# A change to a kernel

A Trainium2 kernel in raw Bass. Each change is traced through the code before it is run; then its result is given, and at the end why.

## The inputs

From the reference program:

~~~python
kernel_name = 'mk_conv_preact_d2_conv_nchw128_3c73a5'
~~~

The reference program's inputs, by name, type and shape:

~~~text
x: float32 [8, 128, 256, 256]
L0_conv_theta_s: float32 [128, 2]
L0_conv_w_dw: float32 [128]
L0_conv_w_pw: float32 [128, 128]
L1_conv_w_c1: float32 [128, 512]
L1_conv_b_c1: float32 [128]
L1_conv_bn1_g: float32 [128]
L1_conv_bn1_b: float32 [128]
L1_conv_dw_w: float32 [128, 1, 3, 3]
L1_conv_dw_b: float32 [128]
L1_conv_gn_g: float32 [128]
L1_conv_gn_b: float32 [128]
L1_conv_pw1_w: float32 [128, 128]
L1_conv_pw1_b: float32 [128]
L1_conv_pw2_w: float32 [128, 128]
L1_conv_pw2_b: float32 [128]
L1_conv_w_c2: float32 [512, 128]
L1_conv_b_c2: float32 [512]
L1_conv_bn2_g: float32 [512]
L1_conv_bn2_b: float32 [512]
~~~

## The kernel

This version passes the check below. Parts that the changes do not touch are left out, as marked.

~~~python
from contextlib import ExitStack
import concourse.bass as bass
from concourse import mybir
F32 = mybir.dt.float32
BF16 = mybir.dt.bfloat16
ALU = mybir.AluOpType
ACT = mybir.ActivationFunctionType
P = 128
B, H, W = 8, 256, 256
HH, HW = H // 2, W // 2
G = 4
BANK = 512
ROWS = 8
CH = ROWS * W
NCH = H // ROWS
SLOTS = 4
NG = NCH // SLOTS
HC = CH // 4
# ... lines 19 to 26 stand in the diff
assert HC == BANK and NCH % SLOTS == 0 and TILE == 2 * BANK
def preact_kernel(nc, x, theta_s, w_dw, w_pwT, w_c1T, b_c1, bn1_g, bn1_b, dw_w, dw_b, gn_g, gn_b,
                  pw1_wT, pw1_b, pw2_wT, pw2_b, w_c2T, b_c2, bn2_g, bn2_b, out):
    x1_dram = nc.dram_tensor("x1_dram", (B * NCH, P, CH), F32, kind="Internal").ap()
    y1_dram = nc.dram_tensor("y1_dram", (B * NT, P, TILE), F32, kind="Internal").ap()
    h2_dram = nc.dram_tensor("h2_dram", (B * NT, P, TILE), F32, kind="Internal").ap()
    with ExitStack() as ctx:
        def sb(name, shape, dt=F32):
            return ctx.enter_context(nc.sbuf_tensor(name, shape, dt))
        def sem(name):
            return ctx.enter_context(nc.semaphore(name))
        ident = sb("ident", [P, P])
        group_mean = sb("group_mean", [P, P])
        all_mean = sb("all_mean", [P, P])
# ... lines 41 to 48 left out
        taps = sb("taps", [P, 9])
        tap_diag = sb("tap_diag", [P, len(PE_TAPS), P])
        bdw = sb("bdw", [P, 1])
        gn = sb("gn", [P, 2])
        pw1T = sb("pw1T", [P, P])
        bpw1 = sb("bpw1", [P, 1])
        pw2T = sb("pw2T", [P, P])
        bpw2 = sb("bpw2", [P, 1])
        c2T = sb("c2T", [P, 4, P])
# ... lines 58 to 68 left out
        scale0, scale0r, q0, bias0 = (small[:, k:k + 1] for k in range(8, 12))
        pad_u = small[:, 12:13]
        q1, bias1, h_scale, h_bias = (small[:, k:k + 1] for k in range(13, 17))
        ln_scale, ln_shift, bias_pw1, h2_mean = (small[:, k:k + 1] for k in range(17, 21))
# ... lines 73 to 78 left out
        w_pw1b = sb("w_pw1b", [P, P])
        stats_x = sb("stats_x", [P, NCH * 4 * 6])
        sums_x1 = sb("sums_x1", [P, 2, NCH])
        stats_y1 = sb("stats_y1", [P, B * NCH * 6])
        stats_o = sb("stats_o", [P, NT * 2 * 6])
        gram = sb("gram", [P, P + 1])
# ... lines 85 to 87 left out
        def cut(n):
            at[0] += n
            assert at[0] <= 38500
            return arena[:, at[0] - n:at[0]]
        ring = cut((SLOTS * ROWS + 2) * W).rearrange("p (r c) -> p r c", c=W)
# ... lines 93 to 98 stand in the diff
        h_pad = cut((HH + 2) * (HW + 2)).rearrange("p (r c) -> p r c", c=HW + 2)
        o_all = cut(HH * HW).rearrange("p (r c) -> p r c", c=HW)
        y1_in = o_in = [cut(TILE) for _ in range(2)]
        a_buf = [cut(BANK) for _ in range(2)]
        h2_buf = [cut(BANK) for _ in range(2)]
        hT_buf = [cut(4 * (P + 1)).rearrange("p (k c) -> p k c", k=4) for _ in range(2)]
        at[0] = (SLOTS * ROWS + 2) * W
        h2_in = [cut(TILE) for _ in range(2)]
        g_buf = [cut(4 * HC).rearrange("p (q n) -> p q n", q=4) for _ in range(2)]
# ... lines 108 to 119 stand in the diff
        vec_ready, vec_done = sem("vec_ready"), sem("vec_done")
        shift_ready, c1_ready = sem("shift_ready"), sem("c1_ready")
# ... lines 122 to 134 stand in the diff
        hT_done, hT_ready = sem("hT_done"), sem("hT_ready")
        gram_done, gram_added = sem("gram_done"), sem("gram_added")
        c2_done, g_ready, s_done = sem("c2_done"), sem("g_ready"), sem("s_done")
        x1_stored = [sem(f"x1_stored{k}") for k in range(2)]
        y1_stored = [sem(f"y1_stored{k}") for k in range(2)]
        h2_stored = [sem(f"h2_stored{k}") for k in range(2)]
        out_stored = [sem(f"out_stored{s}") for s in range(SLOTS)]
        def nth(t, back=0):
            return t + (1 + LEAD - back)
        CONSTS = 7
        PARAMS = [(theta[:, :], theta_s), (wdw[:, :], w_dw), (pwT[:, :], w_pwT), (c1T[:, :, :], w_c1T),
                  (bc1[:, :], b_c1), (bn1[:, 0:1], bn1_g), (bn1[:, 1:2], bn1_b), (taps[:, :], dw_w),
                  (bdw[:, :], dw_b), (gn[:, 0:1], gn_g), (gn[:, 1:2], gn_b), (pw1T[:, :], pw1_wT),
                  (bpw1[:, :], pw1_b), (pw2T[:, :], pw2_wT), (bpw2[:, :], pw2_b), (c2T[:, :, :], w_c2T),
                  (bc2[:, :], b_c2), (bn2[:, 0, :], bn2_g), (bn2[:, 1, :], bn2_b)]
        def wait_alone(eng, value, *sems):
            for s_ in sems:
                eng.wait_ge(s_, value)
            eng.sem_inc(passed, 1)
        block = ctx.enter_context(nc.Block())
        @block.sync
# ... lines 156 to 202 stand in the diff
            def load_output_group(g):
                for s in range(SLOTS):
                    if s % 2 == 0:
                        sp.wait_ge(c2_done, nth(g * SLOTS + s, SLOTS - 1))
                        sp.dma_start(h2_in[s // 2], h2_dram[g * 2 + s // 2]).then_inc(h2_loaded[s // 2], 16)
                    if not isinstance(g, int):
                        sp.wait_ge(out_stored[s], g * 16)
# ... lines 210 to 217 left out
        def _(pool):
# ... lines 219 to 231 left out
            with pool.Fori(0, B) as b:
                with pool.Fori(0, NG) as g:
                    for s in range(SLOTS):
                        pool.wait_ge(out_ready, b * NCH + g * SLOTS + (s + 1))
                        pool.dma_start(out[b, :, bass.ds((g * SLOTS + s) * CH, CH)]
                                       .rearrange("p (r c) -> p r c", c=W), slot(s)).then_inc(out_stored[s], 16)
        @block.scalar
# ... lines 239 to 257 stand in the diff
                    k = s // 2
                    act.wait_ge(c1_done, nth(t))
                    if s % 2 == 0:
                        act.wait_ge(y1_stored[k], b * (16 * NG) + g * 16 + 16)
                        act.wait_ge(y1_counted, nth(t, SLOTS - 1))
                    nc.scalar.activation(y1_out[k][:, (s % 2) * HC:(s % 2 + 1) * HC], ps[:, s, :],
                                         ACT.Identity, bias=bias1).then_inc(y1_ready, 1)
                    if s % 2 == 1:
                        act.wait_ge(y1_ready, nth(t))
# ... lines 267 to 301 stand in the diff
            with act.Fori(0, B * NCH // 2) as i:
                for k in range(2):
                    act.wait_ge(c2_done, nth(i * 2 + k))
                    act.wait_ge(s_done, nth(i * 2 + k, 2))
                    for q in range(4):
                        last = nc.scalar.activation(g_buf[k][:, q, :], ps[:, 4 * k + q, :], ACT.Gelu,
                                                    bias=z_bias[:, q:q + 1], scale=z_scale[:, q:q + 1])
                    last.then_inc(g_ready, 1)
        @block.tensor
        def _(pe):
            mm = nc.tensor.matmul
            for counter in (conv_done, c1_done, dw_done, pw1_done, pw2_done, hT_done, gram_done, c2_done):
                pe.sem_inc(counter, LEAD)
            def channel_means(n, weights):
                pe.wait_ge(mom_ready, n)
                mm(ps_small[:, 0:2], weights[:, :], mom, start=True, stop=True).then_inc(gmom_ready, 1)
            def vector_product(n, weights, vec):
                pe.wait_ge(vec_ready, n)
                mm(ps_small[:, 4:5], weights, vec, start=True, stop=True).then_inc(vec_done, 1)
            def shift_group(b, g):
                for s in range(SLOTS):
# ... lines 323 to 399 stand in the diff
            mm(ps[:, 1, 0:P], h2_mean_row[:, 0, :], h2_mean_row[:, 1, :], start=True, stop=True).then_inc(cov_done, 1)
            pe.wait_ge(cov_ready, 3)
            mm(ps[:, 2, :], gram[:, 0:P], c2T[:, :, :], start=True, stop=True)
            for q in range(4):
                last = mm(ps[:, 3, q:q + 1], c2T[:, q, :], h2_mean, start=True, stop=True)
            last.then_inc(cov_done, 1)
            pe.wait_ge(cov_ready, 4)
            for q in range(4):
                last = mm(ps[:, 4, q:q + 1], cov_w[:, q, :], ones[:, 0:1], start=True, stop=True)
            last.then_inc(cov_done, 1)
            pe.wait_ge(bn2_ready, 1)
            with pe.Fori(0, B * NG) as g:
                for s in range(SLOTS):
# ... lines 413 to 415 left out
                    pe.wait_ge(g_ready, nth(g * SLOTS + s, 2))
                    for q in range(4):
                        last = mm(ps[:, 4 * k + q, :], c2T[:, q, :], h2_in[s // 2][:, k * HC:(k + 1) * HC],
                                  start=True, stop=True)
                    last.then_inc(c2_done, 1)
# ... lines 421 to 427 stand in the diff
                steps[0], steps[1] = base, 0
            def done(ins):
                steps[1] += 1
# ... lines 431 to 472 left out
            tt(c1H[:, 1, :], cov_w[:, 0, :], cov_w[:, 2, :], ALU.subtract)
            tt(c1H[:, 2, :], cov_w[:, 1, :], cov_w[:, 3, :], ALU.add)
            done(tt(c1H[:, 3, :], cov_w[:, 1, :], cov_w[:, 3, :], ALU.subtract))
            done(ts(c1H[:, :, :], c1H[:, :, :], 0.5, None, ALU.mult))
            for n, (dy, dx) in enumerate(PE_TAPS):
                ts(tap_diag[:, n, :], ident[:, :], taps[:, 3 * dy + dx:3 * dy + dx + 1], None, ALU.mult)
            nc.vector.memset(gram[:, :], 0.0).then_inc(setup_done, 1)
# ... lines 480 to 498 stand in the diff
                    op0=ALU.mult, op1=ALU.add).then_inc(u_up, 1)
# ... lines 500 to 532 stand in the diff
                    op0=ALU.mult, op1=ALU.add).then_inc(mom_ready, 1)
                normaliser(b * 2 + 1, b * 2 + 1)
                done(tt(scale0, center_w, rstd, ALU.mult))
                done(tt(scale0r, scale0, right, ALU.mult))
                done(tt(q0, wdw[:, :], rstd, ALU.mult))
                tt(q0, q0, gmom[:, 0:1], ALU.mult).then_inc(vec_ready, 1)
                ts(w_center[:, :], pwT[:, :], scale0, None, ALU.mult)
                ts(w_right[:, :], pwT[:, :], scale0r, None, ALU.mult)
                done(tt(pad_u, gmom[:, 0:1], inv_center_y, ALU.mult))
                for k in range(2):
                    for col in (0, W + 1):
                        ts(u_buf[k][:, :, col], ones[:, 0:ROWS], pad_u, None, ALU.mult)
                done(pad_row(0))
# ... lines 546 to 559 stand in the diff
                ts(mom, mom, 1.0 / (H * W), None, ALU.mult).then_inc(mom_ready, 1)
                normaliser(b * 2 + 2, b * 2 + 2)
                tt(q1, rstd, gmom[:, 0:1], ALU.mult).then_inc(vec_ready, 1)
                done(ts(w_c1b[:, :, :], c1H[:, :, :], rstd, None, ALU.mult))
                dve.wait_ge(vec_done, b * 2 + 2)
                stt(out=bias1, in0=ps_small[:, 4:5], scalar=-2.0, in1=bc1[:, :],
                    op0=ALU.mult, op1=ALU.add).then_inc(c1_ready, 1)
                with dve.Fori(0, NG) as g:
                    for s in range(SLOTS):
                        t = b * NCH + g * SLOTS + s
                        dve.wait_ge(y1_ready, nth(t))
# ... lines 571 to 576 stand in the diff
            done(nc.vector.bn_aggr(mom, stats_y1[:, :]))
            done(ts(tmp, mom[:, 1:2], 1.0, None, ALU.mult))
            root(2 * B + 1)
            done(tt(h_scale, bn1[:, 0:1], rstd, ALU.mult))
            done(tt(tmp, mom[:, 0:1], h_scale, ALU.mult))
            tt(h_bias, bn1[:, 1:2], tmp, ALU.subtract)
            for k in range(2):
                dve.wait_ge(y1_stored[k], 16 * (B * NT // 2) + 16)
            for edge in (0, HH + 1):
                nc.vector.memset(h_pad[:, edge, :], 0.0)
            for edge in (0, HW + 1):
                nc.vector.memset(h_pad[:, 1:HH + 1, edge], 0.0)
            for k in range(2):
                last = nc.vector.memset(hT_buf[k][:, :, P], 1.0)
# ... lines 591 to 626 stand in the diff
                stt(out=mom[:, 1:2], in0=mom[:, 0:1], scalar=mom[:, 0:1], in1=mom[:, 1:2],
                    op0=ALU.mult, op1=ALU.add).then_inc(mom_ready, 1)
                normaliser(b + (2 * B + 1), b + (2 * B + 2))
                done(tt(ln_scale, rstd, gn[:, 0:1], ALU.mult))
                done(stt(out=ln_shift, in0=bdw[:, :], scalar=gmom[:, 0:1], in1=ln_scale,
                         op0=ALU.subtract, op1=ALU.mult))
                tt(ln_shift, ln_shift, gn[:, 1:2], ALU.add).then_inc(vec_ready, 1)
# ... lines 634 to 652 stand in the diff
            dve.wait_ge(gram_added, nth(B * NT, 1))
            ts(h2_mean, gram[:, P:P + 1], 1.0 / count, None, ALU.mult).then_inc(cov_ready, 1)
            dve.wait_ge(cov_done, 1)
            ts(h2_mean_row[:, 0, :], ps[0:1, 0, 0:P], -1.0, None, ALU.mult)
            nc.vector.tensor_copy(h2_mean_row[:, 1, :], ps[0:1, 0, 0:P]).then_inc(cov_ready, 1)
            dve.wait_ge(cov_done, 2)
            stt(out=gram[:, 0:P], in0=gram[:, 0:P], scalar=1.0 / count, in1=ps[:, 1, 0:P],
                op0=ALU.mult, op1=ALU.add).then_inc(cov_ready, 1)
# ... lines 661 to 674 left out
            with dve.Fori(0, B * NG) as g:
                for s in range(SLOTS):
# ... lines 677 to 684 left out
                    cells = slot(s).rearrange("p (r a) c -> p a r c", a=2)
# ... lines 686 to 691 left out
                    for a in range(2):
# ... lines 693 to 695 left out
                        for e in range(2):
                            last = stt(out=pixels[:, e], in0=band, scalar=0.5 - e, in1=pixels[:, e],
# ... lines 698 to 740 left out
~~~

## The check

Each version is built for the chip and then run in the instruction-level simulator with its race detector on. The run must end, and the outputs must be finite and agree with the reference within bounds. A version can fail by a data race, a semaphore race, a deadlock, NaN or inf, wrong values, a read of memory that it has not written, or a refusal by the build. The simulator fills memory that was never written with NaN and refuses most reads of bytes that still belong to an earlier tile. The race detector takes semaphore waits and drains, with what follows from them, as order. Queue order serves between TensorE's matmuls and transposes, except in the row-tile case below; on another engine it does not order a compute instruction's write after an earlier compute instruction's read, whatever the distance. It also counts as data races, when nothing orders them, two engines on one PSUM bank and 32-partition quadrant, reads included; two matmuls from different row tiles of one tiling mode into one bank and quadrant; and two Pool instructions in which different Q7 cores both read or both write the same 16 partitions, the cores being counted from each operand's start partition. A wait on an engine's compute instruction covers its earlier compute instructions. Most reads of SBUF or PSUM bytes last written under another tensor's name are refused, padding included.

## Change 1, to the kernel above

~~~diff
--- before.py
+++ after.py
@@ -19,8 +19,10 @@
 TROWS = 8
 TILE = TROWS * HW
 NT = HH // TROWS
-PE_TAPS = [(0, 0), (0, 1), (0, 2), (1, 0)]
-DVE_TAPS = [(1, 1), (1, 2), (2, 0), (2, 1), (2, 2)]
+PE_TAPS = [(0, 0), (0, 1), (0, 2)]
+DVE_TAPS = [(1, 0), (1, 1), (1, 2), (2, 0), (2, 1), (2, 2)]
+ADDS = len(DVE_TAPS) - 1
+DW_LAG = 2
 EPS = 1e-5
 TINY = 2.0 ** -30
 LEAD = 4
@@ -93,6 +95,7 @@
         u_buf = [cut(ROWS * (W + 2)).rearrange("p (r c) -> p r c", c=W + 2) for _ in range(2)]
         v_buf = [cut(CH) for _ in range(2)]
         x1_buf = [cut(CH) for _ in range(2)]
+        ahead = [cut(CH) for _ in range(SLOTS)]
         squares = cut(CH // 2).bitcast(BF16)
         y1_out = [cut(TILE) for _ in range(2)]
         at[0] = 0
@@ -108,12 +111,15 @@
         s_buf = [cut(4 * HC).rearrange("p (q n) -> p q n", q=4) for _ in range(2)]
         ps = ctx.enter_context(nc.psum_tensor("ps", [P, 8, BANK], F32))
         ps_small = ps[:, 7, :]
+        def banks(k):
+            return ps[:, 4 * k:4 * k + 4, :].rearrange("p a n -> p (a n)")
         def slot(s, above=0, below=0):
             return ring[:, 1 + s * ROWS - above:1 + (s + 1) * ROWS + below, :]
         params_in = sem("params_in")
         passed = sem("passed")
         consts_made = sem("consts_made")
         setup_done = sem("setup_done")
+        primed = sem("primed")
         dve_step = sem("dve_step")
         mom_ready, gmom_ready = sem("mom_ready"), sem("gmom_ready")
         var_ready, std_ready = sem("var_ready"), sem("std_ready")
@@ -122,13 +128,15 @@
         bn1_ready, ln_ready, bn2_ready = sem("bn1_ready"), sem("ln_ready"), sem("bn2_ready")
         cov_ready, cov_done = sem("cov_ready"), sem("cov_done")
         slot_in = [sem(f"slot_in{s}") for s in range(SLOTS)]
-        u_up, u_done, v_done = sem("u_up"), sem("u_done"), sem("v_done")
+        ahead_in = [sem(f"ahead_in{s}") for s in range(SLOTS)]
+        u_up, v_done = sem("u_up"), sem("v_done")
         dw_acc, dw_counted = sem("dw_acc"), sem("dw_counted")
         halves_done, out_ready = sem("halves_done"), sem("out_ready")
         y1_loaded = [sem(f"y1_loaded{k}") for k in range(2)]
         h2_loaded = [sem(f"h2_loaded{k}") for k in range(2)]
         xe_loaded = [sem(f"xe_loaded{s}") for s in range(SLOTS)]
-        x_counted, conv_done, x1_ready, sq_done = sem("x_counted"), sem("conv_done"), sem("x1_ready"), sem("sq_done")
+        x_counted, x_in_psum, u_done = sem("x_counted"), sem("x_in_psum"), sem("u_done")
+        conv_done, x1_ready, sq_done = sem("conv_done"), sem("x1_ready"), sem("sq_done")
         c1_done, y1_ready, y1_counted = sem("c1_done"), sem("y1_ready"), sem("y1_counted")
         h_ready, dw_done, dw_taken = sem("h_ready"), sem("dw_done"), sem("dw_taken")
         pw1_done, a_ready, pw2_done, h2_ready = sem("pw1_done"), sem("a_ready"), sem("pw2_done"), sem("h2_ready")
@@ -156,47 +164,64 @@
         def _(sp):
             for dst, src in PARAMS:
                 sp.dma_start(dst, src).then_inc(params_in, 16)
-            def load_x(b, g, s, above=0, below=0):
+            def load_x_ahead(b, g, s):
+                sp.wait_ge(x_counted, nth(b * NCH + g * SLOTS + s, SLOTS))
+                sp.dma_start(ahead[s], x[b, :, bass.ds((g * SLOTS + s) * CH, CH)]).then_inc(ahead_in[s], 16)
+            def load_ring(b, g, s, first=False, last=False):
+                t = b * NCH + g * SLOTS + s
+                above, below = int(s == 0 and not first), int(s == SLOTS - 1 and not last)
+                wait_alone(sp, nth(t, SLOTS), x_in_psum)
+                sp.wait_ge(u_done, nth(t, SLOTS if s == SLOTS - 1 else SLOTS - 1))
                 sp.dma_start(slot(s, above, below),
                              x[b, :, bass.ds(((g * SLOTS + s) * ROWS - above) * W, (ROWS + above + below) * W)]
                              .rearrange("p (r c) -> p r c", c=W)).then_inc(slot_in[s], 16)
-            def load_shift_group(b, g, first=False, last=False):
-                for s in range(SLOTS):
-                    if first:
-                        sp.wait_ge(x_counted, nth(b * NCH + (NCH - SLOTS + s)))
-                    else:
-                        sp.wait_ge(x1_ready, nth(b * NCH + g * SLOTS + s, SLOTS))
-                    load_x(b, g, s, int(s == 0 and not first), int(s == SLOTS - 1 and not last))
-            with sp.Fori(0, B) as b:
-                wait_alone(sp, nth(b * NCH, 1), c1_done)
+            def load_group(b, g, following, first=False, last=False):
+                for s in range(SLOTS):
+                    load_ring(b, g, s, first, last)
+                    if following and not first:
+                        load_x_ahead(b + 1, g, s)
+                if following and first:
+                    sp.wait_ge(c1_done, nth(b * NCH, 1))
+                    for s in range(SLOTS):
+                        load_x_ahead(b + 1, g, s)
+            def load_image(b, following):
+                load_group(b, 0, following, first=True)
+                with sp.Fori(1, NG - 1) as g:
+                    load_group(b, g, following)
+                load_group(b, NG - 1, following, last=True)
+                wait_alone(sp, nth((b + 1 + int(following)) * NCH, 1), x_counted)
                 with sp.Fori(0, NG) as g:
                     for s in range(SLOTS):
-                        sp.wait_ge(x_counted, nth(b * NCH + g * SLOTS + s, SLOTS))
-                        load_x(b, g, s)
-                load_shift_group(b, 0, first=True)
-                with sp.Fori(1, NG - 1) as g:
-                    load_shift_group(b, g)
-                load_shift_group(b, NG - 1, last=True)
-                sp.wait_ge(x1_ready, nth(b * NCH, 1 - NCH))
-                wait_alone(sp, b * (16 * NCH // 2) + (16 * NCH // 2 + 16), *x1_stored)
-                with sp.Fori(0, NG) as g:
-                    for s in range(SLOTS):
-                        sp.wait_ge(c1_done, nth(b * NCH + g * SLOTS + s, SLOTS))
-                        sp.dma_start(slot(s), x1_dram[b * NCH + g * SLOTS + s]
-                                     .rearrange("p (r c) -> p r c", c=W)).then_inc(slot_in[s], 16)
+                        wait_alone(sp, nth(b * NCH + g * SLOTS + s, SLOTS), c1_done)
+                        sp.wait_ge(x1_stored[s % 2], b * (8 * NCH) + g * (8 * SLOTS) + (s // 2 * 16 + 32))
+                        sp.dma_start(ahead[s], x1_dram[b * NCH + g * SLOTS + s]).then_inc(ahead_in[s], 16)
+            with sp.Fori(0, NG) as g:
+                for s in range(SLOTS):
+                    load_x_ahead(0, g, s)
+            with sp.Fori(0, B - 1) as b:
+                load_image(b, following=True)
+            load_image(B - 1, following=False)
             for k in range(2):
                 sp.wait_ge(y1_stored[k], 16 * (B * NT // 2) + 16)
             sp.wait_ge(bn1_ready, 1)
-            with sp.Fori(0, B) as b:
+            def planes_step(b, i, new, old):
+                for k in range(2):
+                    j = i * 2 + k
+                    if new:
+                        sp.wait_ge(h_ready, nth(b * NT + j, 2))
+                        sp.dma_start(y1_in[k], y1_dram[b * NT + j]).then_inc(y1_loaded[k], 16)
+                    if old:
+                        for half in range(2):
+                            sp.wait_ge(h2_ready, nth((b - 1) * (2 * NT) + j * 2 + half))
+                            sp.dma_start(h2_dram[(b - 1) * NT + j, :, half * BANK:(half + 1) * BANK], h2_buf[half]
+                                         ).then_inc(h2_stored[half], 16)
+            def planes(b, new=True, old=True):
                 with sp.Fori(0, NT // 2) as i:
-                    for k in range(2):
-                        sp.wait_ge(h_ready, nth(b * NT + i * 2 + k, 2))
-                        sp.dma_start(y1_in[k], y1_dram[b * NT + i * 2 + k]).then_inc(y1_loaded[k], 16)
-                with sp.Fori(0, NT) as j:
-                    for k in range(2):
-                        sp.wait_ge(h2_ready, nth(b * (2 * NT) + j * 2 + k))
-                        sp.dma_start(h2_dram[b * NT + j, :, k * BANK:(k + 1) * BANK], h2_buf[k]
-                                     ).then_inc(h2_stored[k], 16)
+                    planes_step(b, i, new, old)
+            planes(0, old=False)
+            with sp.Fori(1, B) as b:
+                planes(b)
+            planes(B, new=False)
             for k in range(2):
                 sp.wait_ge(h2_stored[k], 16 * (B * NT) + 16)
             sp.wait_ge(bn2_ready, 1)
@@ -239,19 +264,39 @@
         def _(act):
             for stored in x1_stored + y1_stored + h2_stored:
                 act.sem_inc(stored, 16)
-            for counter in (sq_done, y1_ready, h_ready, a_ready, hT_ready, g_ready):
+            for counter in (x_in_psum, x1_ready, sq_done, y1_ready, h_ready, a_ready, hT_ready, g_ready):
                 act.sem_inc(counter, LEAD)
             def square_root(n):
                 act.wait_ge(var_ready, n)
                 nc.scalar.activation(std, var, ACT.Sqrt).then_inc(std_ready, 1)
-            def square_group(b, g):
-                for s in range(SLOTS):
-                    i = g * SLOTS + s
-                    act.wait_ge(x1_ready, nth(b * NCH + i))
-                    act.dma_start(x1_dram[b * NCH + i], x1_buf[s % 2]).then_inc(x1_stored[s % 2], 16)
-                    act.wait_ge(sq_done, nth(b * NCH + i, 1))
-                    nc.scalar.activation(squares, x1_buf[s % 2], ACT.Square,
-                                         accum_out=sums_x1[:, 1, bass.ds(i, 1)]).then_inc(sq_done, 1)
+            def put_x(b, g, s):
+                t = b * NCH + g * SLOTS + s
+                k = s % 2
+                act.wait_ge(slot_in[s], b * (16 * NG) + g * 16 + 16)
+                act.wait_ge(x1_ready, nth(t, 2))
+                nc.scalar.activation(banks(k), slot(s).rearrange("p r c -> p (r c)"), ACT.Identity,
+                                     bias=bias0).then_inc(x_in_psum, 1)
+            def take_x1(b, g, s):
+                i = g * SLOTS + s
+                t = b * NCH + i
+                k = s % 2
+                act.wait_ge(conv_done, nth(t))
+                act.wait_ge(x1_stored[k], b * (8 * NCH) + g * (8 * SLOTS) + (s // 2 * 16 + 16))
+                act.wait_ge(sq_done, nth(t, 2))
+                nc.scalar.activation(x1_buf[k], banks(k), ACT.Identity,
+                                     accum_out=sums_x1[:, 0, bass.ds(i, 1)]).then_inc(x1_ready, 1)
+                act.wait_ge(x1_ready, nth(t))
+                act.dma_start(x1_dram[t], x1_buf[k]).then_inc(x1_stored[k], 16)
+                act.wait_ge(sq_done, nth(t, 1))
+                nc.scalar.activation(squares, x1_buf[k], ACT.Square,
+                                     accum_out=sums_x1[:, 1, bass.ds(i, 1)]).then_inc(sq_done, 1)
+            def shift_group(b, g, first=False):
+                for s in range(SLOTS):
+                    put_x(b, g, s)
+                    if s:
+                        take_x1(b, g, s - 1)
+                    elif not first:
+                        take_x1(b, g - 1, SLOTS - 1)
             def y1_group(b, g):
                 for s in range(SLOTS):
                     t = b * NCH + g * SLOTS + s
@@ -267,35 +312,51 @@
                         act.dma_start(y1_dram[b * NT + g * 2 + k], y1_out[k]).then_inc(y1_stored[k], 16)
             with act.Fori(0, B) as b:
                 square_root(b * 2 + 1)
-                with act.Fori(0, NG) as g:
-                    square_group(b, g)
+                act.wait_ge(primed, b + 2)
+                shift_group(b, 0, first=True)
+                with act.Fori(1, NG) as g:
+                    shift_group(b, g)
+                take_x1(b, NG - 1, SLOTS - 1)
                 square_root(b * 2 + 2)
                 act.wait_ge(c1_ready, b + 1)
                 with act.Fori(0, NG) as g:
                     y1_group(b, g)
             square_root(2 * B + 1)
             act.wait_ge(bn1_ready, 1)
-            with act.Fori(0, B) as b:
-                act.wait_ge(h2_ready, nth(b * (2 * NT), 1))
-                with act.Fori(0, NT // 2) as i:
-                    for k in range(2):
-                        act.wait_ge(y1_loaded[k], b * (16 * NT // 2) + i * 16 + 16)
-                        nc.scalar.activation(h_pad[:, bass.ds((i * 2 + k) * TROWS + 1, TROWS), 1:HW + 1],
+            def planes_step(b, i, new, old):
+                for k in range(2):
+                    j = i * 2 + k
+                    n = (b - 1) * (2 * NT) + j * 2
+                    if old:
+                        for half in range(2):
+                            act.wait_ge(pw1_done, nth(n + half))
+                            act.wait_ge(pw2_done, nth(n + half, 2))
+                            nc.scalar.activation(a_buf[half], ps[:, half, :], ACT.Gelu,
+                                                 bias=bias_pw1).then_inc(a_ready, 1)
+                        act.wait_ge(h2_ready, nth(n + 1))
+                    if new:
+                        act.wait_ge(y1_loaded[k], b * (8 * NT) + i * 16 + 16)
+                        nc.scalar.activation(h_pad[:, bass.ds(j * TROWS + 1, TROWS), 1:HW + 1],
                                              y1_in[k].rearrange("p (r c) -> p r c", c=HW), ACT.Gelu,
                                              bias=h_bias, scale=h_scale).then_inc(h_ready, 1)
-                square_root(b + (2 * B + 2))
-                act.wait_ge(ln_ready, b + 1)
-                with act.Fori(0, NT) as j:
-                    n = b * (2 * NT) + j * 2
-                    for k in range(2):
-                        act.wait_ge(pw1_done, nth(n + k))
-                        act.wait_ge(pw2_done, nth(n + k, 2))
-                        nc.scalar.activation(a_buf[k], ps[:, k, :], ACT.Gelu, bias=bias_pw1).then_inc(a_ready, 1)
-                    for k in range(2):
-                        act.wait_ge(hT_done, nth(n + k))
-                        act.wait_ge(gram_done, nth(b * NT + j, 1))
-                        nc.scalar.activation(hT_buf[k][:, :, 0:P], ps[:, 4 + k, :].rearrange("p (k c) -> p k c", k=4),
-                                             ACT.Copy).then_inc(hT_ready, 1)
+                    if old:
+                        for half in range(2):
+                            act.wait_ge(hT_done, nth(n + half))
+                            act.wait_ge(gram_done, nth((b - 1) * NT + j, 1))
+                            nc.scalar.activation(hT_buf[half][:, :, 0:P],
+                                                 ps[:, 4 + half, :].rearrange("p (k c) -> p k c", k=4),
+                                                 ACT.Copy).then_inc(hT_ready, 1)
+            def planes(b, new=True, old=True):
+                if old:
+                    act.wait_ge(ln_ready, b)
+                with act.Fori(0, NT // 2) as i:
+                    planes_step(b, i, new, old)
+                if new:
+                    square_root(b + (2 * B + 2))
+            planes(0, old=False)
+            with act.Fori(1, B) as b:
+                planes(b)
+            planes(B, new=False)
             act.wait_ge(var_ready, 3 * B + 2)
             nc.scalar.activation(z_std[:, :], z_tmp, ACT.Sqrt).then_inc(std_ready, 1)
             act.wait_ge(bn2_ready, 1)
@@ -323,77 +384,119 @@
                     t = b * NCH + g * SLOTS + s
                     k = s % 2
                     pe.wait_ge(v_done, t + 1)
-                    pe.wait_ge(x1_ready, nth(t, 2))
+                    pe.wait_ge(x_in_psum, nth(t))
                     for r in range(4):
                         mm(ps[:, 4 * k + r, :], w_center[:, :], v_buf[k][:, r * BANK:(r + 1) * BANK],
-                           start=True, stop=False)
+                           start=False, stop=False, skip_group_check=True)
                         last = mm(ps[:, 4 * k + r, :], w_right[:, :], u_buf[k][:, 2 * r:2 * r + 2, 2:W + 2],
-                                  start=False, stop=True)
+                                  start=False, stop=True, skip_group_check=True)
                     last.then_inc(conv_done, 1)
-            def c1_group(b, g):
+            def c1_group(b, g, last_image):
                 for s in range(SLOTS):
                     t = b * NCH + g * SLOTS + s
-                    pe.wait_ge(slot_in[s], b * (48 * NG) + g * 16 + (32 * NG + 16))
+                    pe.wait_ge(ahead_in[s], b * (32 * NG) + g * 16 + ((16 if last_image else 32) * NG + 16))
                     pe.wait_ge(y1_ready, nth(t, SLOTS))
-                    cells = slot(s).rearrange("p (r a) (c e) -> p a e r c", a=2, e=2)
+                    cells = ahead[s].rearrange("p (r a c e) -> p a e r c", a=2, c=HW, e=2)
                     for q in range(4):
                         last = mm(ps[:, s, :], w_c1b[:, q, :], cells[:, q // 2, q % 2, :, :],
                                   start=(q == 0), stop=(q == 3))
                     last.then_inc(c1_done, 1)
-            pe.wait_ge(setup_done, 1)
-            with pe.Fori(0, B) as b:
+            def prime(bank):
+                return mm(ps[:, bank, :], ident[:, :], c2T[:, :, :], start=True, stop=True)
+            def image(b, last_image=False):
                 channel_means(b * 2 + 1, group_mean)
                 vector_product(b * 2 + 1, pwT[:, :], q0)
-                wait_alone(pe, b + 1, shift_ready)
-                with pe.Fori(0, NG) as g:
+                pe.wait_ge(shift_ready, b + 1)
+                prime(7).then_inc(primed, 1)
+                pe.wait_ge(primed, b + 2)
+                shift_group(b, 0)
+                with pe.Fori(1, NG) as g:
                     shift_group(b, g)
                 channel_means(b * 2 + 2, group_mean)
                 vector_product(b * 2 + 2, c1T[:, 0, :], q1)
                 wait_alone(pe, b + 1, c1_ready)
                 with pe.Fori(0, NG) as g:
-                    c1_group(b, g)
-            def dw_tile(b, j, last_tile=False):
+                    c1_group(b, g, last_image)
+            pe.wait_ge(setup_done, 1)
+            for bank in range(7):
+                last = prime(bank)
+            last.then_inc(primed, 1)
+            with pe.Fori(0, B - 1) as b:
+                image(b)
+            image(B - 1, last_image=True)
+            def first_conv(b, j, back):
+                n = b * (2 * NT) + j * 2
+                pe.wait_ge(gram_added, nth(b * NT + j, back))
+                for half in range(2):
+                    pe.wait_ge(a_ready, nth(n + half, 2))
+                    mm(ps[:, half, :], w_pw1b[:, :], o_all[:, bass.ds(j * TROWS + 4 * half, 4), :],
+                       start=True, stop=True).then_inc(pw1_done, 1)
+            def second_conv(b, j):
+                n = b * (2 * NT) + j * 2
+                for half in range(2):
+                    pe.wait_ge(a_ready, nth(n + half))
+                    pe.wait_ge(h2_ready, nth(n + half, 2))
+                    mm(ps[:, 2 + half, :], pw2T[:, :], a_buf[half], start=True, stop=True).then_inc(pw2_done, 1)
+            def turn_h2(b, j):
+                n = b * (2 * NT) + j * 2
+                for half in range(2):
+                    pe.wait_ge(h2_ready, nth(n + half))
+                    pe.wait_ge(hT_ready, nth(n + half, 2))
+                    for c in range(4):
+                        last = nc.tensor.transpose(ps[:, 4 + half, c * P:(c + 1) * P],
+                                                   h2_buf[half][:, c * P:(c + 1) * P], ident[:, :])
+                    last.then_inc(hT_done, 1)
+            def gram_tile(b, j):
+                n = b * (2 * NT) + j * 2
+                pe.wait_ge(gram_added, nth(b * NT + j, 1))
+                for half in range(2):
+                    pe.wait_ge(hT_ready, nth(n + half))
+                    for c in range(4):
+                        last = mm(ps[:, 0, 0:P + 1], hT_buf[half][:, c, 0:P], hT_buf[half][:, c, :],
+                                  start=(half == 0 and c == 0), stop=(half == 1 and c == 3))
+                last.then_inc(gram_done, 1)
+            def dw_half(b, j, half, last_tile=False):
                 pe.wait_ge(h_ready, nth(b * NT + j, 0 if last_tile else -1))
-                for k in range(2):
-                    pe.wait_ge(dw_taken, nth(b * (2 * NT) + j * 2 + k, 2))
-                    for n, (dy, dx) in enumerate(PE_TAPS):
-                        last = mm(ps[:, 6 + k, :], tap_diag[:, n, :],
-                                  h_pad[:, bass.ds(j * TROWS + (4 * k + dy), 4), dx:dx + HW],
-                                  start=(n == 0), stop=(n == len(PE_TAPS) - 1))
-                    last.then_inc(dw_done, 1)
+                pe.wait_ge(dw_taken, nth(b * (2 * NT) + j * 2 + half, 2))
+                for n, (dy, dx) in enumerate(PE_TAPS):
+                    last = mm(ps[:, 6 + half, :], tap_diag[:, n, :],
+                              h_pad[:, bass.ds(j * TROWS + (4 * half + dy), 4), dx:dx + HW],
+                              start=(n == 0), stop=(n == len(PE_TAPS) - 1))
+                last.then_inc(dw_done, 1)
+            def planes_step(b, j, new, old):
+                early = isinstance(j, int)
+                if old:
+                    first_conv(b - 1, j, back=1 if early and j == 0 else 2)
+                if new and not early:
+                    dw_half(b, j - DW_LAG, 0)
+                if old:
+                    second_conv(b - 1, j)
+                if new and not early:
+                    dw_half(b, j - DW_LAG, 1)
+                if old and not (early and j == 0):
+                    gram_tile(b - 1, j - 1)
+                if old:
+                    turn_h2(b - 1, j)
+            def planes(b, new=True, old=True):
+                if old:
+                    pe.wait_ge(ln_ready, b)
+                for j in range(DW_LAG):
+                    planes_step(b, j, new, old)
+                with pe.Fori(DW_LAG, NT) as j:
+                    planes_step(b, j, new, old)
+                if old:
+                    gram_tile(b - 1, NT - 1)
+                if new:
+                    for j in range(NT - DW_LAG, NT):
+                        for half in range(2):
+                            dw_half(b, j, half, last_tile=(j == NT - 1))
+                    channel_means(b + (2 * B + 1), all_mean)
+                    vector_product(b + (2 * B + 1), pw1T[:, :], ln_shift)
             pe.wait_ge(bn1_ready, 1)
-            with pe.Fori(0, B) as b:
-                wait_alone(pe, nth(b * NT, 1), gram_added)
-                with pe.Fori(0, NT - 1) as j:
-                    dw_tile(b, j)
-                dw_tile(b, NT - 1, last_tile=True)
-                channel_means(b + (2 * B + 1), all_mean)
-                vector_product(b + (2 * B + 1), pw1T[:, :], ln_shift)
-                wait_alone(pe, b + 1, ln_ready)
-                with pe.Fori(0, NT) as j:
-                    n = b * (2 * NT) + j * 2
-                    for k in range(2):
-                        pe.wait_ge(a_ready, nth(n + k, 2))
-                        mm(ps[:, k, :], w_pw1b[:, :], o_all[:, bass.ds(j * TROWS + 4 * k, 4), :],
-                           start=True, stop=True).then_inc(pw1_done, 1)
-                    for k in range(2):
-                        pe.wait_ge(a_ready, nth(n + k))
-                        pe.wait_ge(h2_ready, nth(n + k, 2))
-                        mm(ps[:, 2 + k, :], pw2T[:, :], a_buf[k], start=True, stop=True).then_inc(pw2_done, 1)
-                    for k in range(2):
-                        pe.wait_ge(h2_ready, nth(n + k))
-                        pe.wait_ge(hT_ready, nth(n + k, 2))
-                        for c in range(4):
-                            last = nc.tensor.transpose(ps[:, 4 + k, c * P:(c + 1) * P],
-                                                       h2_buf[k][:, c * P:(c + 1) * P], ident[:, :])
-                        last.then_inc(hT_done, 1)
-                    pe.wait_ge(gram_added, nth(b * NT + j, 1))
-                    for k in range(2):
-                        pe.wait_ge(hT_ready, nth(n + k))
-                        for c in range(4):
-                            last = mm(ps[:, 6, 0:P + 1], hT_buf[k][:, c, 0:P], hT_buf[k][:, c, :],
-                                      start=(k == 0 and c == 0), stop=(k == 1 and c == 3))
-                    last.then_inc(gram_done, 1)
+            planes(0, old=False)
+            with pe.Fori(1, B) as b:
+                planes(b)
+            planes(B, new=False)
             pe.wait_ge(cov_ready, 1)
             mm(ps[0:1, 0, 0:P], h2_mean, ident[:, :], start=True, stop=True).then_inc(cov_done, 1)
             pe.wait_ge(cov_ready, 2)
@@ -421,7 +524,7 @@
         @block.vector
         def _(dve):
             stt, ts, tt = nc.vector.scalar_tensor_tensor, nc.vector.tensor_scalar, nc.vector.tensor_tensor
-            for counter in (x_counted, x1_ready, y1_counted, dw_taken, h2_ready, gram_added, s_done):
+            for counter in (x_counted, u_done, y1_counted, dw_taken, h2_ready, gram_added, s_done):
                 dve.sem_inc(counter, LEAD)
             steps = [0, 0]
             def start_steps(base):
@@ -480,19 +583,18 @@
             dve.wait_ge(setup_done, 1)
             SETUP_STEPS = 23
             assert steps[1] == SETUP_STEPS
-            def count_x_group(b, g):
-                for s in range(SLOTS):
-                    dve.wait_ge(slot_in[s], b * (48 * NG) + g * 16 + 16)
-                    rows = slot(s).rearrange("p r c -> p (r c)")
-                    for r in range(4):
-                        last = nc.vector.bn_stats(stats_x[:, bass.ds((g * SLOTS + s) * 24 + 6 * r, 6)],
-                                                  rows[:, r * BANK:(r + 1) * BANK])
-                    last.then_inc(x_counted, 1)
-            def shift_rows(b, g, s, last_group=False):
+            def count_x(b, g, s):
+                seen = g * 16 + 16 if isinstance(b, int) else (b - 1) * (32 * NG) + g * 16 + (16 * NG + 16)
+                dve.wait_ge(ahead_in[s], seen)
+                for r in range(4):
+                    last = nc.vector.bn_stats(stats_x[:, bass.ds((g * SLOTS + s) * 24 + 6 * r, 6)],
+                                              ahead[s][:, r * BANK:(r + 1) * BANK])
+                last.then_inc(x_counted, 1)
+            def shift_rows(b, g, s):
                 t = b * NCH + g * SLOTS + s
                 k = s % 2
                 for near in range(s, min(s + 2, SLOTS)):
-                    dve.wait_ge(slot_in[near], b * (48 * NG) + g * 16 + (16 * NG + 16))
+                    dve.wait_ge(slot_in[near], b * (16 * NG) + g * 16 + 16)
                 dve.wait_ge(conv_done, nth(t, 2))
                 u = u_buf[k][:, :, 1:W + 1]
                 stt(out=u, in0=ring[:, s * ROWS:(s + 1) * ROWS, :], scalar=up, in1=slot(s),
@@ -500,33 +602,19 @@
                 dve.wait_ge(u_up, t + 1)
                 stt(out=u, in0=ring[:, s * ROWS + 2:(s + 1) * ROWS + 2, :], scalar=down, in1=u,
                     op0=ALU.mult, op1=ALU.add).then_inc(u_done, 1)
-                dve.wait_ge(u_done, t + 1)
+                dve.wait_ge(u_done, nth(t))
                 stt(out=v_buf[k].rearrange("p (r c) -> p r c", c=W), in0=u_buf[k][:, :, 0:W], scalar=left, in1=u,
                     op0=ALU.mult, op1=ALU.add).then_inc(v_done, 1)
-            def make_x1(b, g, s):
-                i = g * SLOTS + s
-                t = b * NCH + i
-                k = s % 2
-                dve.wait_ge(conv_done, nth(t))
-                dve.wait_ge(x1_stored[k], b * (8 * NCH) + g * (8 * SLOTS) + (s // 2 * 16 + 16))
-                dve.wait_ge(sq_done, nth(t, 2))
-                stt(out=x1_buf[k], in0=ps[:, 4 * k:4 * k + 4, :].rearrange("p a n -> p (a n)"), scalar=bias0,
-                    in1=slot(s).rearrange("p r c -> p (r c)"), op0=ALU.add, op1=ALU.add,
-                    accum_out=sums_x1[:, 0, bass.ds(i, 1)]).then_inc(x1_ready, 1)
-            def shift_group(b, g, first=False):
+            def shift_group(b, g, following):
                 for s in range(SLOTS):
                     shift_rows(b, g, s)
-                    if s:
-                        make_x1(b, g, s - 1)
-                    elif not first:
-                        make_x1(b, g - 1, SLOTS - 1)
+                    if following:
+                        count_x(b + 1, g, s)
             def pad_row(row):
                 return ts(ring[:, row, :], ones[:, :], gmom[:, 0:1], None, ALU.mult)
             IMAGE_STEPS = 26
-            with dve.Fori(0, B) as b:
+            def image(b, following=True):
                 start_steps(b * IMAGE_STEPS + SETUP_STEPS)
-                with dve.Fori(0, NG) as g:
-                    count_x_group(b, g)
                 wait_alone(dve, nth(b * NCH, 1 - NCH), x_counted)
                 done(nc.vector.bn_aggr(mom, stats_x[:, :]))
                 stt(out=mom[:, 1:2], in0=mom[:, 0:1], scalar=mom[:, 0:1], in1=mom[:, 1:2],
@@ -546,14 +634,11 @@
                 dve.wait_ge(vec_done, b * 2 + 1)
                 done(ts(bias0, ps_small[:, 4:5], -1.0, None, ALU.mult))
                 ts(tmp, bias0, 1.0, None, ALU.mult).then_inc(shift_ready, 1)
-                dve.wait_ge(shift_ready, b + 1)
-                shift_group(b, 0, first=True)
-                with dve.Fori(1, NG - 1) as g:
-                    shift_group(b, g)
-                dve.wait_ge(v_done, b * NCH + (NCH - SLOTS))
+                wait_alone(dve, b + 1, shift_ready)
+                with dve.Fori(0, NG - 1) as g:
+                    shift_group(b, g, following)
                 done(pad_row(SLOTS * ROWS + 1))
-                shift_group(b, NG - 1)
-                make_x1(b, NG - 1, SLOTS - 1)
+                shift_group(b, NG - 1, following)
                 dve.wait_ge(x1_ready, nth(b * NCH, 1 - NCH))
                 dve.wait_ge(sq_done, nth(b * NCH, 1 - NCH))
                 done(nc.vector.tensor_reduce(mom, sums_x1[:, :, :], mybir.AxisListType.X, ALU.add))
@@ -571,6 +656,12 @@
                         nc.vector.bn_stats(stats_y1[:, bass.ds(t * 6, 6)],
                                            y1_out[s // 2][:, (s % 2) * HC:(s % 2 + 1) * HC]
                                            ).then_inc(y1_counted, 1)
+            with dve.Fori(0, NG) as g:
+                for s in range(SLOTS):
+                    count_x(0, g, s)
+            with dve.Fori(0, B - 1) as b:
+                image(b)
+            image(B - 1, following=False)
             assert steps[1] == IMAGE_STEPS
             start_steps(B * IMAGE_STEPS + SETUP_STEPS)
             dve.wait_ge(y1_counted, nth(B * NCH, 1))
@@ -591,36 +682,62 @@
             last.then_inc(bn1_ready, 1)
             dve.wait_ge(bn1_ready, 1)
             MIDDLE = B * IMAGE_STEPS + SETUP_STEPS + steps[1]
-            def dw_tile(b, j, last_tile=False):
-                n = b * (2 * NT) + j * 2
-                chain = b * (NT * 8) + j * 8
+            def dw_half(b, j, half, last_tile=False):
+                n = b * (2 * NT) + j * 2 + half
+                chain = b * (NT * 2 * ADDS) + j * (2 * ADDS) + half * ADDS
                 dve.wait_ge(h_ready, nth(b * NT + j, 0 if last_tile else -1))
+                o = o_all[:, bass.ds(j * TROWS + 4 * half, 4), :]
                 for i, (dy, dx) in enumerate(DVE_TAPS):
-                    for k in range(2):
-                        o = o_all[:, bass.ds(j * TROWS + 4 * k, 4), :]
-                        h = h_pad[:, bass.ds(j * TROWS + (4 * k + dy), 4), dx:dx + HW]
-                        w = taps[:, 3 * dy + dx:3 * dy + dx + 1]
-                        if i == 0:
-                            dve.wait_ge(dw_done, nth(n + k))
-                            stt(out=o, in0=h, scalar=w, in1=ps[:, 6 + k, :].rearrange("p (r c) -> p r c", c=HW),
-                                op0=ALU.mult, op1=ALU.add).then_inc(dw_taken, 1)
-                            continue
-                        if i == 1:
-                            dve.wait_ge(dw_taken, nth(n + k))
-                        else:
-                            dve.wait_ge(dw_acc, chain + (2 * (i - 2) + k + 1))
+                    h = h_pad[:, bass.ds(j * TROWS + (4 * half + dy), 4), dx:dx + HW]
+                    w = taps[:, 3 * dy + dx:3 * dy + dx + 1]
+                    if i == 0:
+                        dve.wait_ge(dw_done, nth(n))
+                        stt(out=o, in0=h, scalar=w, in1=ps[:, 6 + half, :].rearrange("p (r c) -> p r c", c=HW),
+                            op0=ALU.mult, op1=ALU.add).then_inc(dw_taken, 1)
+                        dve.wait_ge(dw_taken, nth(n))
+                    else:
                         stt(out=o, in0=h, scalar=w, in1=o, op0=ALU.mult, op1=ALU.add).then_inc(dw_acc, 1)
-                for k in range(2):
-                    dve.wait_ge(dw_acc, chain + (6 + k + 1))
-                    nc.vector.bn_stats(stats_o[:, bass.ds(j * 12 + 6 * k, 6)],
-                                       o_all[:, bass.ds(j * TROWS + 4 * k, 4), :].rearrange("p r c -> p (r c)")
-                                       ).then_inc(dw_counted, 1)
+                        dve.wait_ge(dw_acc, chain + i)
+                nc.vector.bn_stats(stats_o[:, bass.ds(j * 12 + 6 * half, 6)],
+                                   o.rearrange("p r c -> p (r c)")).then_inc(dw_counted, 1)
+            def make_h2(b, j):
+                for half in range(2):
+                    n = b * (2 * NT) + j * 2 + half
+                    dve.wait_ge(pw2_done, nth(n))
+                    dve.wait_ge(h2_stored[half], b * (16 * NT) + j * 16 + 16)
+                    dve.wait_ge(hT_done, nth(n, 2))
+                    stt(out=h2_buf[half].rearrange("p (r c) -> p r c", c=HW),
+                        in0=ps[:, 2 + half, :].rearrange("p (r c) -> p r c", c=HW), scalar=bpw2[:, :],
+                        in1=h_pad[:, bass.ds(j * TROWS + (4 * half + 1), 4), 1:HW + 1],
+                        op0=ALU.add, op1=ALU.add).then_inc(h2_ready, 1)
+            def add_gram(b, j):
+                dve.wait_ge(gram_done, nth(b * NT + j))
+                dve.wait_ge(gram_added, nth(b * NT + j, 1))
+                tt(gram[:, :], gram[:, :], ps[:, 0, 0:P + 1], ALU.add).then_inc(gram_added, 1)
+            def planes_step(b, j, new, old):
+                early = isinstance(j, int)
+                if new and not early:
+                    dw_half(b, j - DW_LAG, 0)
+                if old:
+                    make_h2(b - 1, j)
+                if old and not (early and j == 0):
+                    add_gram(b - 1, j - 1)
+                if new and not early:
+                    dw_half(b, j - DW_LAG, 1)
             PLANE_STEPS = 13
-            with dve.Fori(0, B) as b:
+            def planes(b, new=True, old=True):
+                for j in range(DW_LAG):
+                    planes_step(b, j, new, old)
+                with dve.Fori(DW_LAG, NT) as j:
+                    planes_step(b, j, new, old)
+                if old:
+                    add_gram(b - 1, NT - 1)
+                if not new:
+                    return
+                for j in range(NT - DW_LAG, NT):
+                    for half in range(2):
+                        dw_half(b, j, half, last_tile=(j == NT - 1))
                 start_steps(b * PLANE_STEPS + MIDDLE)
-                with dve.Fori(0, NT - 1) as j:
-                    dw_tile(b, j)
-                dw_tile(b, NT - 1, last_tile=True)
                 wait_alone(dve, b * (2 * NT) + 2 * NT, dw_counted)
                 done(nc.vector.bn_aggr(mom, stats_o[:, :]))
                 done(tt(mom[:, 0:1], mom[:, 0:1], bdw[:, :], ALU.add))
@@ -634,19 +751,10 @@
                 done(ts(w_pw1b[:, :], pw1T[:, :], ln_scale, None, ALU.mult))
                 dve.wait_ge(vec_done, b + (2 * B + 1))
                 tt(bias_pw1, ps_small[:, 4:5], bpw1[:, :], ALU.add).then_inc(ln_ready, 1)
-                with dve.Fori(0, NT) as j:
-                    n = b * (2 * NT) + j * 2
-                    for k in range(2):
-                        dve.wait_ge(pw2_done, nth(n + k))
-                        dve.wait_ge(h2_stored[k], b * (16 * NT) + j * 16 + 16)
-                        dve.wait_ge(hT_done, nth(n + k, 2))
-                        stt(out=h2_buf[k].rearrange("p (r c) -> p r c", c=HW),
-                            in0=ps[:, 2 + k, :].rearrange("p (r c) -> p r c", c=HW), scalar=bpw2[:, :],
-                            in1=h_pad[:, bass.ds(j * TROWS + (4 * k + 1), 4), 1:HW + 1],
-                            op0=ALU.add, op1=ALU.add).then_inc(h2_ready, 1)
-                    dve.wait_ge(gram_done, nth(b * NT + j))
-                    dve.wait_ge(gram_added, nth(b * NT + j, 1))
-                    tt(gram[:, :], gram[:, :], ps[:, 6, 0:P + 1], ALU.add).then_inc(gram_added, 1)
+            planes(0, old=False)
+            with dve.Fori(1, B) as b:
+                planes(b)
+            planes(B, new=False)
             assert steps[1] == PLANE_STEPS
             start_steps(MIDDLE + B * PLANE_STEPS)
             count = float(B * HH * HW)
~~~

### Trace

1. Hunks in order. Constants: `NCH`=32, `NG`=8, `NT`=16. `nth(t, back)` is the count once item t−back is done.
- Taps: 3 on PE, 6 on DVE; `ADDS`=5, `DW_LAG`=2.
- `ahead`: four new buffers of 2048 floats.
- `banks(k)`, `primed`, `ahead_in[4]`, `x_in_psum` are added.
- SP: x of image b+1 and x1 go into `ahead`; the ring is loaded once per image; y1 loads interleave with h2 stores.
- ACT: `put_x` seeds PSUM, `take_x1` evacuates it; plane stages of images b and b−1 interleave.
- PE: shift matmuls use `start=False`; `prime` is added; c1 reads `ahead`; gram moves to bank 0.
- DVE: `u_done` gains LEAD and `x1_ready` moves to ACT; `make_x1` and a `v_done` wait are removed; planes interleave.

2. Arena: 8704+4128+4096+4096+8192+1024+2048 = 32288 ≤ 38500. The allocation of `cov_w` is left out.

3. `ahead_in[s]` counts. The prologue adds 128; a following image adds 128 for x, then 128 for x1.
- `count_x(b+1,g)` waits 256b+16g+144: 144 at b=0,g=0, the first load after the prologue.
- `c1_group` waits 256b+16g+272.
- For b=7 it waits 1792+16g+144; 1920 stands before that image, so 1936 is its first x1 load.
All three agree.

4. Can `ahead` be overwritten under a reader? x loads wait `x_counted` of chunk t−4. The first group also waits `c1_done` at `nth(b * NCH, 1)`, the previous image's last c1. x1 loads follow `wait_alone(... x_counted)` for the whole next image, and `c1_done` t−4. `x1_stored[k]` after chunk i is 16+256b+16(i//2+1), which equals the waited 256b+32g+16(s//2)+32. Each semaphore has one DMA in flight.

5. Ring. Slot s<3 is last read by chunk t−3's first stt (row above), which precedes its `u_done`; the load waits back 3. Slot 3 with row 33 is read by chunk t−4; the load waits back 4. `put_x` reads are covered by `x_in_psum` t−4. `slot_in` waits are 128b+16g+16 on ACT and DVE, matching eight loads per image.

6. Does the removed `v_done` wait expose `pad_row(33)`? Row 33 is read by chunk 27's second stt (rows 26..33), and `dve.wait_ge(u_done, nth(t))` follows it. The group-6 DMA into row 33 was waited through `slot_in[3]`. `pad_row(0)` follows chunk 28's read by the `u_up` wait, and group 1's load of row 0 waits `u_done` of chunk 1. Both pads are ordered.

7. Seeded accumulation. The Trainium skill, "PSUM — Partial Sum Buffer", states that ScalarE writes leave the written-bits alone, and that a matmul without the first flag adds only where a bit is set.
- Banks 0–6 are primed over all 512 columns.
- c1 rewrites banks 0–3 whole with `start=(q == 0)`, so their bits end set.
- Banks 4–6 see no later start in this phase.
- Bank 7 is cleared by `channel_means` and `vector_product`, and `prime(7)` resets it each image after `shift_ready`, which follows DVE's read of `ps_small[:, 4:5]`.
The result is x+`bias0`+conv, the sum that `make_x1` formed. The 2048-element PSUM operand is under ScalarE's 4K limit.

8. Shift-phase PSUM order. `act.wait_ge(primed, b + 2)` chains through PE and `shift_ready` to DVE, which waited every `y1_ready` of image b−1 and wrote `bias0`. So `put_x` follows the old ACT reads of banks 0–3. `put_x(t)` waits `x1_ready` t−2, PE waits `x_in_psum` t, and `take_x1` waits `conv_done` t. The second `channel_means` into bank 7 follows `mom_ready`, after DVE's wait on the last `x1_ready`.

9. Shift-phase progress. `load_ring(g,0)` needs `u_done` of (g−1,1), which needs `count_x(g−1,0)`, already loaded. `load_ring(g,2)` needs (g−1,3), whose slot is in. ACT's `take_x1(t−1)` needs `shift_rows(t−1)`, which needs slots up to t only. `stats_x` is rewritten after `done(bn_aggr)`; the body of `done` is left out. No cycle forms.

10. `h_pad` holds two images. ACT overwrites tile j (rows 8j+1..8j+8) after `h2_ready` at `nth(n + 1)`, which is the old residual read of exactly those rows. Old depthwise reads precede `ln_ready`, which ACT waits. `dw_half(j−2)` reads rows up to 8(j−2)+9, inside tile j−1, and waits `h_ready` j−1. Tile 15 waits itself and reads pad row 129.

11. `o_all`. DVE's write of tile j−2 waits `dw_done`, issued on PE after `first_conv(b−1, j−2)`, so that wait covers the read. `dw_acc` has no LEAD, and chain+i runs 1..5 for the first half and 6..10 for the second. `bn_stats` follows the fifth wait.

12. Do pw1 and gram collide in bank 0?
- `gram_tile(j−1)` follows `second_conv(j)`, which waited `a_ready` n, ACT's read of bank 0.
- `first_conv(j+1)` waits `gram_added` back 2, that is gram j−1, the latest written.
- j=0 uses back 1, the previous image's gram 15. j=1 has no gram before it in the image.
- The tail gram 15 waits `gram_added` 14.
ACT and DVE reads of the bank alternate through these waits.

13. Banks 6 and 7 and per-image weights. PE waits `ln_ready` b before the next depthwise write to bank 7. `w_pw1b` and `bias_pw1` are rewritten after `add_gram(b−1, 15)`, whose `gram_done` wait covers pw1 and, through `a_ready`, ACT's Gelu. `hT_buf` writes wait `gram_done` j−1.

14. Plane progress at step j=5.
- PE needs `gram_added` 3 (DVE step 4), `h_ready` 4, and `dw_taken` of (2,1), done in DVE step 4.
- DVE's `make_h2(5)` needs `pw2_done`, `h2_stored` of tile 4 and `hT_done` of tile 4.
- `add_gram(4)` needs `hT_ready` 4 from ACT step 4.
- SP issues y1 tile 5 before waiting `h2_ready` 5.
Every wait points backwards. `y1_loaded` 128b+16i+16 and `h2_stored` 256b+16j+16 match the DMA counts.

15. Step asserts. No `done` call is added or removed. `planes(B, new=False)` returns before `start_steps`, leaving 13, and `image` leaves 26.

16. Weighing. No unordered access, miscount or cycle was found in the printed lines. The riskiest new access is the `start=False` accumulation onto ACT-written banks, closed by `prime(7).then_inc(primed, 1)` with `act.wait_ge(primed, b + 2)`. Bank 0 sharing comes next, closed by the `gram_added` wait in `first_conv`. Remaining risk lies in register use by the larger loops and in lines left out. The version is expected to pass.

Verdict before the run: it passes the check (chance of passing: 72 in 100).

### Result

The version passed the check.

## Why change 1 passed

A near version failed with a data race:

~~~text
PsumBankConflict: PSUM bank conflict (core 0): PE WRITE(ps) and the earlier DVE READ(ps) both use PSUM bank 0, partitions 0-31, and nothing orders them: the earlier instruction is DVE instruction #2895 and engine PE is only synchronized with DVE instructions through #2894.
Prior Instruction I-3986 : DVE TensorTensor wait:S[gram_added]>=R[DVE_tmp_3983] out=[dt.float32@gram_set:[[129, 128], [1, 129]]] in=[dt.float32@gram_set:[[129, 128], [1, 129]], dt.float32@ps_set:[[4096, 128], [1, 129]]] op=AluOpType.add  update:S[gram_added]++1
[cut]
~~~

From that version to this one:

~~~diff
--- before.py
+++ after.py
@@ -449,4 +449,5 @@
             def gram_tile(b, j):
                 n = b * (2 * NT) + j * 2
+                pe.wait_ge(gram_added, nth(b * NT + j, 1))
                 for half in range(2):
                     pe.wait_ge(hT_ready, nth(n + half))
~~~

The change moves the gram accumulation from bank 6 to `ps[:, 0, 0:P + 1]`, so bank 0 now carries PE's pw1 and gram writes, ACT's Gelu read and DVE's read in `add_gram`. The check counts two engines on one bank and quadrant, with no wait between them, as a race; the Trainium skill, "PSUM — Partial Sum Buffer", states the same collision rule.

Inside the loop, gram j−1 follows `first_conv(b - 1, j, ...)`, whose `gram_added` wait with `back` 2 covers the read of gram j−2. The tail call `gram_tile(b - 1, NT - 1)` has no further `first_conv` before it: the last one, at j=15, covers gram 13 only. Gram 15 must follow DVE's read of gram 14, and `pe.wait_ge(gram_added, nth(b * NT + j, 1))` in `gram_tile` gives that order.

The near version lacks this line. Its message names the `add_gram` TensorTensor, I-3986, reading bank 0, with PE synchronized through #2894 and the read at #2895. The PE write is not named; it is likely the tail gram 15. That gap of one fits: gram 15 waits `hT_ready`, which chains to `make_h2` of tile 15, while `add_gram` of tile 14 comes after it on DVE.

The passing kernel had the same wait for bank 6. The chip was not run.

The trace in hindsight. The forecast was right. Step 12 decided it: "The tail gram 15 waits `gram_added` 14" is the line the near version lacks. Steps 1 to 15 hold. Step 16 fell short: it ranked bank 0 second and credited only the wait in `first_conv`, which does not cover the tail; the wait in `gram_tile` does. Steps 6 and 9 rested on the left-out rest of `done` (only its `steps[1] += 1` is printed), step 15 on `done` calls in lines left out, and step 2 on the left-out allocation of `cov_w`. The result settles, for the build and simulator, the doubts about register use, the step asserts and the `start=False` accumulation onto ACT-written banks.

To carry over. When a stage is delayed by one tile and moved into a shared PSUM bank, check its tail call after the loop separately, since the neighbouring stage whose wait orders the bank inside the loop does not run again before it.
